# A change to a kernel

A Trainium2 kernel in raw Bass. Each change is traced through the code before it is run; then its result is given, and at the end why.

## The inputs

From the reference program:

~~~python
kernel_name = 'mk_xattn_seq_d4_seqx_r8_82c14f'
~~~

The reference program's inputs, by name, type and shape:

~~~text
x: float32 [32, 64, 128]
ctx_1024: float32 [32, 64, 128]
mask_BxSxS2_ik0: int32 [32, 64, 64]
mask_BxSxS2_if1: int32 [32, 64, 64]
mask_BxSxS_ik0: int32 [32, 64, 64]
mask_BxSxS2_ik1: int32 [32, 64, 64]
L0_xattn_sa_wq: float32 [128, 128]
L0_xattn_sa_bq: float32 [128]
L0_xattn_sa_wk: float32 [128, 128]
L0_xattn_sa_bk: float32 [128]
L0_xattn_sa_wv: float32 [128, 128]
L0_xattn_sa_bv: float32 [128]
L0_xattn_sa_wo: float32 [128, 128]
L0_xattn_sa_bo: float32 [128]
L0_xattn_ca_wq: float32 [128, 128]
L0_xattn_ca_bq: float32 [128]
L0_xattn_ca_wk: float32 [128, 128]
L0_xattn_ca_bk: float32 [128]
L0_xattn_ca_wv: float32 [128, 128]
L0_xattn_ca_bv: float32 [128]
L0_xattn_ca_wo: float32 [128, 128]
L0_xattn_ca_bo: float32 [128]
L0_xattn_ff_w1: float32 [128, 512]
L0_xattn_ff_b1: float32 [512]
L0_xattn_ff_w2: float32 [512, 128]
L0_xattn_ff_b2: float32 [128]
L0_xattn_ln1_g: float32 [128]
L0_xattn_ln1_b: float32 [128]
L0_xattn_ln2_g: float32 [128]
L0_xattn_ln2_b: float32 [128]
L0_xattn_ln3_g: float32 [128]
L0_xattn_ln3_b: float32 [128]
L1_xattn_norm1_w: float32 [128]
L1_xattn_norm2_w: float32 [128]
L1_xattn_norm3_w: float32 [128]
L1_xattn_sa_wq: float32 [128, 128]
L1_xattn_sa_wk: float32 [128, 128]
L1_xattn_sa_wv: float32 [128, 128]
L1_xattn_sa_wo: float32 [128, 128]
L1_xattn_ca_wq: float32 [128, 128]
L1_xattn_ca_wk: float32 [128, 128]
L1_xattn_ca_wv: float32 [128, 128]
L1_xattn_ca_wo: float32 [128, 128]
L1_xattn_gate_w: float32 [8, 128]
L1_xattn_exp_w1: float32 [8, 512, 128]
L1_xattn_exp_w2: float32 [8, 128, 512]
L1_xattn_sh_w1: float32 [512, 128]
L1_xattn_sh_w2: float32 [128, 512]
L2_xattn_Wq: float32 [128, 128]
L2_xattn_bq: float32 [128]
L2_xattn_Wk: float32 [128, 128]
L2_xattn_bk: float32 [128]
L2_xattn_Wv: float32 [128, 128]
L2_xattn_bv: float32 [128]
L2_xattn_Wo: float32 [128, 128]
L2_xattn_bo: float32 [128]
L2_xattn_ln_g: float32 [128]
L2_xattn_ln_b: float32 [128]
L3_xattn_W_q: float32 [128, 128]
L3_xattn_W_k: float32 [128, 128]
L3_xattn_W_v: float32 [128, 128]
L3_xattn_W_o: float32 [128, 128]
L3_xattn_w1: float32 [128, 128]
L3_xattn_b1: float32 [128]
L3_xattn_w2: float32 [128, 128]
L3_xattn_b2: float32 [128]
~~~

## The kernel

This version passes the check below. Parts that the changes do not touch are left out, as marked.

~~~python
from contextlib import ExitStack
import numpy as np
import concourse.bass as bass
from concourse import mybir
F32 = mybir.dt.float32
F32R = mybir.dt.float32r
BF16 = mybir.dt.bfloat16
I32 = mybir.dt.int32
U32 = mybir.dt.uint32
ACT = mybir.ActivationFunctionType
ALU = mybir.AluOpType
AX = mybir.AxisListType
B, S, D = 32, 64, 128
TOK = 2 * S
NP = B // 2
E, HID = 8, 512
HC = HID // 128
TILE = 512
NT = B * S // TILE
SUB = TILE // 128
NTOK = B * S
NB = (2 * NTOK + E * 127) // 128
JB = NB + 1
SPAN = (E * NTOK + E * 128) // (2 * NP)
WIDE = D + 2
NOWHERE = 1 << 20
LOOK = 8
EPS = 1e-5
NEG = -1e20
HEADS = [16, 16, 16, 16, 16, 8]
SELF = [True, False, True, False, False, False]
MASKED = [True, True, True, True, True, False]
POST = ["ln", "ln", "rms", "rms", "ln", "none"]
LN_BEFORE = [0, NP, 2 * NP, 2 * NP, 2 * NP, 3 * NP]
VECS = ["bq0", "bk0", "bq1", "bk1", "bq4", "bk4", "bv0", "bv1", "bv4",
        "g1", "b1", "g2", "b2", "n1", "n2", "n3", "gL2", "bL2", "l3b1", "l3b2"] + \
       [f"ffb1_{c}" for c in range(HC)]
VCOL = {name: n for n, name in enumerate(VECS)}
ROWS = ["g1", "b1", "g2", "b2", "g3", "b3", "gL2", "bL2", "bo0", "bo1", "bo4", "ffb2"]
ROW = {name: n for n, name in enumerate(ROWS)}
BIASED = {0: 0, 1: 1, 4: 2}
C_ID, C_J16, C_J8, C_IOTA, C_BASE = 0, 128, 132, 134, 142
C_STEP, C_UPTO, C_BLOCK = 150, 166, 230
C_O16 = C_BLOCK + JB
C_O8, C_END = C_O16 + 64, C_O16 + 96
OFF_PROJ, OFF_V, OFF_SCORE, OFF_PV, OFF_OUT, OFF_XT = 0, 1, 2, 3, 4, 5
OFF_F = 6
OFF_FY, OFF_FN, OFF_FB = 7, 8, 9
OFF_R1, OFF_R2, OFF_RP, OFF_RS = 6, 7, 8, 9
OFF_L3, OFF_ST = 7, 8
FF, RO, LAST = 1, 3, 5
STEADY = [6, 10, 10, NP, 8, 8]
LAST_OFF = OFF_FB
class Pair:
    def __init__(self, phase, i, half, parity):
        self.phase, self.i, self.p = phase, i, parity
        self.n = i + NP * phase
        self.half = half + NP // 2 * phase
def run_slots(eng, phases, slot, before=(), after=()):
    def fixed(s):
        def at(off):
            m = s - off
            if not 0 <= m < len(phases) * NP:
                return None
            i = m % NP
            return Pair(phases[m // NP], i, i // 2, i % 2)
        return at
    before, after = dict(before), dict(after)
# ... lines 69 to 79 left out
                def at(off, h=h, u=u):
                    return Pair(phase, 2 * h + (u - off), h + (u - off) // 2, (u - off) % 2)
# ... lines 82 to 86 left out
GROUPS = [[0, 1, 2, 3], [4, 5]]
def build(nc, a, out_t):
    ctx = ExitStack()
    with ctx:
        def sb(name, shape, dt=F32):
            return ctx.enter_context(nc.sbuf_tensor(name, shape, dt))
        def sem(name):
            return ctx.enter_context(nc.semaphore(name))
        cst = sb("cst", [128, C_END])
# ... lines 96 to 104 left out
        ident = cst[:, C_ID:C_ID + 128]
# ... lines 106 to 111 left out
        half_neg, eps = sb("half_neg", [128, 1]), sb("eps", [128, 1])
        zero_rows = sb("zero_rows", [32, SPAN // 32, WIDE])
        stage_x = sb("stage_x", [128, 2, TOK])
        stage_kv = sb("stage_kv", [128, 2, TOK])
        stage_m = sb("stage_m", [128, 2, 2 * S], I32)
        q_t, k_t = sb("q_t", [128, 2, TOK]), sb("k_t", [128, 2, TOK])
        k_by_j = sb("k_by_j", [128, 2, 4, TOK])
        prob = sb("prob", [128, 2, 16 * S])
        order_raw = prob[:, 1, 0:256].rearrange("p (a t) -> p a t", a=2)
        v_16 = sb("v_16", [128, 2, 2, 8, 32])
        v_8 = sb("v_8", [128, 2, 2, 4, 32])
        neg_m = sb("neg_m", [128, 2, 2, S], BF16)
        top = sb("top", [128, 2, 16])
        prob_t = sb("prob_t", [128, 2, 2, 512])
        inv = sb("inv", [128, 2, D])
        heads_t = sb("heads_t", [128, 2, TOK])
        y = sb("y", [128, 2, D])
        squares = sb("squares", [128, 2, D])
        stats = sb("stats", [128, 2, 6])
        moments = sb("moments", [128, 2, 2])
        spread = sb("spread", [128, 2, 1])
        rstd = sb("rstd", [128, 2, 1])
        normed = sb("normed", [128, 2, D])
        scaled = sb("scaled", [128, 2, D])
# ... lines 136 to 144 left out
        sorted_rows = nc.dram_tensor("sorted_rows", [E * NTOK + E * 128, WIDE], F32).ap()
        expert_out = nc.dram_tensor("expert_out", [2 * NTOK, D], F32).ap()
# ... lines 147 to 168 left out
        place_f, place = sb("place_f", [128, NP, 2]), sb("place", [128, NP, 2], U32)
        count, n_blocks, end = (sb(k, [128, E]) for k in ("count", "n_blocks", "end"))
        fills = sb("fills", [128, E, NP])
        sums = sb("sums", [128, E, E])
        past, past_n = sb("past", [128, JB, E]), sb("past_n", [128, JB, E])
        own, start, row_f, own_f = (sb(k, [128, JB]) for k in ("own", "start", "row_f", "own_f"))
        row_of, weight_of = sb("row_of", [128, JB], I32), sb("weight_of", [128, JB], I32)
        ps = ctx.enter_context(nc.psum_tensor("ps", [128, 8, 512], F32))
        B_PROJ, B_HEADS, B_OUT, B_F = 4, 5, 6, 7
        XT, FB, OUT = (slice(128 * n, 128 * n + 128) for n in range(3))
        B_SH, B_SY = (0, 1), (2, 3)
        B_XT, B_H, B_Y = (0, 1), (2, 3), (6, 7)
        loaded = {k: sem(f"loaded_{k}") for k in ("small", "x_tok", "rows", "wat", "ff", "l3", "order", "mo")}
        set_zero, set_id, set_bv, set_order, set_mm, set_bias, set_rows = (
            sem(k) for k in ("set_zero", "set_id", "set_bv", "set_order", "set_mm", "set_bias", "set_rows"))
        ld_x = [sem(f"ld_x{p}") for p in range(2)]
        ld_kv = [sem(f"ld_kv{p}") for p in range(2)]
        ld_m = [sem(f"ld_m{p}") for p in range(2)]
        proj_d, vproj_d, score_d, pt0_d, pt1_d, pv_d, out_d, xt_d = (
            sem(k) for k in ("proj_d", "vproj_d", "score_d", "pt0_d", "pt1_d", "pv_d", "out_d", "xt_d"))
        q_e, k_e, v_e, exp_d, pt0_e, pt1_e, xt_e = (
            sem(k) for k in ("q_e", "k_e", "v_e", "exp_d", "pt0_e", "pt1_e", "xt_e"))
        top_d, sub_d, inv_d, heads_d, y_d, bns_d, agg_d, spread_d, norm_d = (
            sem(k) for k in ("top_d", "sub_d", "inv_d", "heads_d", "y_d", "bns_d", "agg_d", "spread_d", "norm_d"))
        neg_d, mask_d = sem("neg_d"), sem("mask_d")
        round_d = sem("round_d")
        kj_d, rstd_d, gsc_d, res_d = (sem(k) for k in ("kj_d", "rstd_d", "gsc_d", "res_d"))
        f_h, f_r, f_acc, f_y, f_st, f_ag, f_sp, f_rs, f_nn, f_z, f_w, f_x, f_ms, f_me, f_rr, f_xn, f_back, f_xt = (
            sem(f"f_{k}") for k in ("h", "r", "acc", "y", "st", "ag", "sp", "rs", "nn", "z", "w", "x",
# ... lines 198 to 212 left out
        def v(name):
            return vec[:, VCOL[name]:VCOL[name] + 1]
        def heads(pair):
            return HEADS[pair.phase]
        def wait_apart(eng, sem_, value):
            eng.wait_ge(loaded["small"], 48)
            eng.wait_ge(sem_, value)
        def wait_pair(eng, sem_, pair, back=0, apart=False):
            if isinstance(pair.n, int) and pair.n - back < 0:
                return
            (wait_apart if apart else lambda e, *x: e.wait_ge(*x))(eng, sem_, pair.n + (1 - back))
        def wait_own(eng, sem_, pr, back=0, apart=False):
            if isinstance(pr.i, int) and pr.i - back < 0:
                return
            (wait_apart if apart else lambda e, *x: e.wait_ge(*x))(eng, sem_, pr.i + (1 - back))
        def own_ones(pair, k):
            at_ = C_O16 + 32 * k if heads(pair) == 16 else C_O8
            return cst[:, at_:at_ + 32]
        def row_buffer(pair):
            return token_rows[:, pair.i, 0, 0:D] if pair.phase == RO else normed[:, pair.p, :]
        load_at = {2 * NP + n: n for n in range(1 + E)}
        clears = 2 * NP
        def follows(at, off, phase):
            pr = at(off)
            return pr if pr is not None and pr.phase == phase else None
        block = ctx.enter_context(nc.Block())
        @block.sync
        def _(sp):
            sp.dma_start(wat[:, 0:1, :, :], a["wat"][:, 0:1, :, :]).then_inc(loaded["wat"], 16)
            sp.dma_start(vec[:, :], a["vec"]).then_inc(loaded["small"], 16)
            sp.dma_start(cst[:, :], a["cst"]).then_inc(loaded["small"], 16)
            sp.dma_start(order_raw, a["order"]).then_inc(loaded["order"], 16)
            sp.dma_start(gatew[:, :], a["gatew"]).then_inc(loaded["small"], 16)
            def load_ff():
                sp.dma_start(ffw1[:, :, :], a["ffw1"]).then_inc(loaded["ff"], 16)
                sp.dma_start(ffw2[:, :, :, :], a["ffw2"]).then_inc(loaded["ff"], 16)
            def load_expert(e):
                sp.dma_start(mow1[:, e, :], a["mow1"][:, e, :]).then_inc(loaded["mo"], 16)
                sp.dma_start(mow2[:, e, :], a["mow2"][:, e, :]).then_inc(loaded["mo"], 16)
            def load_last():
                sp.dma_start(l3w1[:, :, :], a["l3w1"]).then_inc(loaded["l3"], 16)
                sp.dma_start(l3w2[:, :, :, :], a["l3w2"]).then_inc(loaded["l3"], 16)
            masks = [a["m0"], a["m1"], a["m2"], a["m1"], a["m4"], None]
            def load(pr):
                ph, i, p = pr.phase, pr.i, pr.p
                if ph == FF + 1:
                    sp.wait_ge(f_xt, i + 1 if isinstance(i, int) else NP)
                elif ph == RO + 1:
                    sp.wait_ge(c_xt, i // 2 + 1 if isinstance(i, int) else NP // 2)
                wait_pair(sp, proj_d, pr, 2)
                if ph == 0:
                    tok = a["x_t"][bass.ds(i, 1), :, :].rearrange("a p t -> p (a t)")
# ... lines 265 to 267 left out
                src = tok if SELF[ph] else a["ctx_t"][bass.ds(i, 1), :, :].rearrange("a p t -> p (a t)")
                wait_pair(sp, vproj_d, pr, 2)
                sp.dma_start(stage_kv[:, p, :], src).then_inc(ld_kv[p], 16)
                if MASKED[ph]:
# ... lines 272 to 274 left out
            def slot(at):
                pr = at(OFF_PROJ)
                if pr is not None:
                    load(pr)
                pr = follows(at, OFF_ST, LAST)
                if pr is not None:
                    wait_own(sp, l_y, pr)
                    cols = bass.ds(pr.i * TOK, TOK)
                    sp.dma_start(out_t[:, cols], x_t[:, cols]).then_inc(stored, 16)
            def load_rows(j):
                if j >= LOOK:
                    sp.wait_ge(st_rows[j % LOOK], 16 * (j // LOOK))
                row = sp.value_load(row_of[0:1, j:j + 1], min_val=0, max_val=E * NTOK + (E - 1) * 128)
                sp.dma_start(rows_in[:, j % LOOK, :], sorted_rows[bass.ds(row, 128), :]).then_inc(ld_rows[j % LOOK], 16)
            def blocks():
                sp.wait_ge(n_t, 1)
                sp.wait_ge(sent, 16 * 2 * NP)
                for j in range(NB):
                    load_rows(j)
            def fetch(k):
                if k == 0:
                    for q in range(LOOK):
                        sp.wait_ge(st_rows[q], 16 * len(range(q, NB, LOOK)))
                sp.dma_start(got[:, 0, 2 * k:2 * k + 2, :],
                             expert_out[256 * k:256 * k + 256, :].rearrange("(i p) d -> p i d", p=128)).then_inc(got_d[k], 16)
# ... lines 300 to 307 left out
        def _(pool):
            pool.memset(v_16[:, :, :, :, :], 0.0).then_inc(set_zero, 1)
            pool.memset(v_8[:, :, :, :, :], 0.0).then_inc(set_zero, 1)
            pool.memset(half_neg[:, :], -0.5).then_inc(set_zero, 1)
            pool.memset(eps[:, :], EPS).then_inc(set_zero, 1)
            pool.memset(zero_rows[:, :, 0:D], 0.0).then_inc(set_zero, 1)
            pool.memset(zero_rows[:, :, D:D + 1].bitcast(I32), NOWHERE).then_inc(set_zero, 1)
            pool.memset(zero_rows[:, :, D + 1:WIDE], 0.0).then_inc(set_zero, 1)
            pool.iota(token_rows[:, :, :, D:D + 1].rearrange("p i n d -> p i (n d)").bitcast(I32),
                      [[128, NP], [NTOK, 2]], base=0, channel_multiplier=1).then_inc(set_zero, 1)
            pool.memset(taken[:, 0, :], 0.0).then_inc(set_zero, 1)
            pool.wait_ge(set_zero, 9)
            pool.wait_ge(loaded["small"], 48)
            def slot(at):
                pr = follows(at, OFF_FN, FF)
                if pr is not None:
                    wait_own(pool, f_sp, pr)
                    wait_own(pool, f_nn, pr, 2)
                    pool.tensor_tensor(rstd_f[:, pr.p, :], spread_f[:, pr.p, :], half_neg[:, :], ALU.pow)\
                        .then_inc(f_rs, 1)
                pr = follows(at, OFF_FB, FF)
                if pr is not None:
                    wait_own(pool, f_ms, pr)
# ... lines 331 to 336 left out
                if pr is not None:
                    p = pr.p
                    wait_own(pool, f_nn, pr)
                    wait_own(pool, f_x, pr, 2)
                    pool.tensor_tensor(z_f[:, p, :], n_f[:, p, :], rows[:, ROW["g3"], :], ALU.mult).then_inc(f_z, 1)
                    wait_own(pool, f_z, pr)
                    wait_own(pool, f_xn, pr, 2)
# ... lines 344 to 346 left out
                if pr is not None and POST[pr.phase] == "ln":
# ... lines 348 to 351 left out
                    if isinstance(pr.n, int) and pr.n == 0:
                        pool.wait_ge(loaded["rows"], 16)
                        pool.wait_ge(set_bias, 4)
                    wait_pair(pool, norm_d, pr)
                    if not (isinstance(pr.n, int) and pr.n == 0):
                        pool.wait_ge(res_d, pr.n)
                    pool.tensor_tensor(scaled[:, p, :], normed[:, p, :], g, ALU.mult).then_inc(gsc_d, 1)
                    pool.wait_ge(gsc_d, pr.i + LN_BEFORE[pr.phase] + 1)
                    pool.tensor_tensor(x_tok[:, pr.i, :], scaled[:, p, :], b, ALU.add).then_inc(res_d, 1)
# ... lines 361 to 402 left out
            def blocks():
                for j in range(NB):
                    pool.wait_ge(b_y, j + 1)
                    pool.indirect_dma_start(expert_out, bass.IndirectOffsetOnAxis(rows_in[:, j % LOOK, D:D + 1].bitcast(U32), 0),
                                            rows_out[:, j % LOOK, :], None, bounds_check=2 * NTOK - 1, oob_is_err=False)\
                        .then_inc(st_rows[j % LOOK], 16)
            def gathered(k):
                pool.wait_ge(c_y, k + 1)
                pool.tensor_tensor(x_tok[:, 2 * k:2 * k + 2, :], y2[:, k % 2, :, :],
                                   row_bias[:, 2:3, :].broadcast_to([128, 2, D]), ALU.add).then_inc(c_res, 1)
# ... lines 413 to 417 left out
        def _(pe):
            def bias_rows():
                pe.wait_ge(set_bv, 3)
                pe.wait_ge(loaded["wat"], 32)
                for ph, c in BIASED.items():
                    mm = pe.matmul(ps[:, B_OUT, c * D:(c + 1) * D], bv_cols[:, c, :], wat[:, ph, 3, :],
                                   start=True, stop=True)
                mm.then_inc(set_mm, 1)
            def bias_out():
                pe.wait_ge(set_bias, 1)
            pe.wait_ge(loaded["wat"], 16)
            pe.wait_ge(set_id, 1)
            def score_round(pr, r):
                if r == 1:
                    wait_pair(pe, round_d, pr)
                p, nj = pr.p, heads(pr) // 4
                masked = MASKED[pr.phase]
                for bank in range(2):
                    rows_g = slice(32 * (2 * bank + r), 32 * (2 * bank + r) + 32)
                    for b in range(2):
                        mm = pe.matmul(
                            ps[S * b:S * b + S, 2 * p + bank, r * nj * S:(r + 1) * nj * S].rearrange("p (h k) -> p h k", k=S),
                            q_t[rows_g, p, S * b:S * b + S], k_by_j[rows_g, p, 0:nj, S * b:S * b + S],
                            start=not masked and r == 0, stop=True, skip_group_check=True)
                return mm
            def slot(at):
# ... lines 444 to 453 left out
                if pr is not None:
                    wait_own(pe, f_r, pr)
                    for c in range(HC):
                        mm = pe.matmul(ps[:, B_F, 0:D], hid_f[:, pr.p, c, :], ffw2[:, 0, c, :], start=c == 0, stop=c == HC - 1)
                    mm.then_inc(f_acc, 1)
                pr = follows(at, OFF_L3, LAST)
                if pr is not None:
# ... lines 461 to 464 left out
                if pr is not None:
                    p, npr = pr.p, heads(pr) // 2
                    wait_pair(pe, exp_d, pr)
                    for half, done in enumerate((pt0_d, pt1_d)):
                        for k in range(npr // 2):
                            q = half * (npr // 2) + k
                            mm = pe.transpose(ps[:, 2 * p + half, k * 128:(k + 1) * 128],
                                              prob[:, p, q * 128:(q + 1) * 128], ident)
                        mm.then_inc(done, 1)
                        scored = at(OFF_SCORE)
                        if half == 0 and scored is not None:
                            score_round(scored, 1).then_inc(score_d, 1)
                pr = at(OFF_XT)
                if pr is not None:
                    wait_pair(pe, norm_d, pr)
                    done = follows(at, OFF_FB, FF)
                    if done is not None:
                        wait_own(pe, f_xn, done)
                        pe.transpose(ps[:, B_OUT, FB], xn_f[:, done.p, :], ident).then_inc(f_back, 1)
                    pe.transpose(ps[:, B_OUT, XT], row_buffer(pr), ident).then_inc(xt_d, 1)
                pr = follows(at, OFF_RP, RO)
                if pr is not None:
# ... lines 487 to 489 left out
                    else:
                        pe.wait_ge(set_order, 1)
                    wait_own(pe, r_k, pr, 1)
                    pe.wait_ge(r_lc, min(pr.i + 2, NP))
# ... lines 494 to 497 left out
                if pr is not None:
# ... lines 499 to 502 left out
                    for b in range(2):
                        for par in range(2):
                            mm = pe.matmul(ps[S * par:S * par + S, B_PROJ, 256 + 64 * b:320 + 64 * b]
                                           .rearrange("p (h d) -> p h d", d=dk),
                                           stage_kv[:, p, S * b:S * b + S], wv[:, par], start=True, stop=True,
                                           skip_group_check=True)
                    mm.then_inc(vproj_d, 1)
                pr = at(OFF_PROJ)
                if pr is not None:
                    ph, p = pr.phase, pr.p
                    pe.wait_ge(ld_x[p], 16 * (pr.half + 1))
                    pe.wait_ge(ld_kv[p], 16 * (pr.half + 1))
                    pe.matmul(ps[:, B_PROJ, 0:128], wat[:, ph, 0, :], stage_x[:, p, :], start=True, stop=True)
                    pe.matmul(ps[:, B_PROJ, 128:256], wat[:, ph, 1, :], stage_kv[:, p, :], start=True, stop=True)\
                        .then_inc(proj_d, 1)
                pr = at(OFF_SCORE)
                if pr is not None and at(OFF_PV) is None:
                    score_round(pr, 1).then_inc(score_d, 1)
                pr = at(OFF_OUT)
                if pr is not None:
                    wait_pair(pe, heads_d, pr)
                    before = at(OFF_XT)
                    if before is not None:
                        wait_pair(pe, xt_e, before)
                        before = follows(at, OFF_FB, FF)
                        if before is not None:
                            wait_own(pe, f_xt, before)
                    pe.matmul(ps[:, B_OUT, OUT], heads_t[:, pr.p, :], wat[:, pr.phase, 3, :], start=True, stop=True)\
                        .then_inc(out_d, 1)
                pr = follows(at, OFF_F, FF)
                if pr is not None:
# ... lines 534 to 538 left out
                    for c in range(HC):
                        mm = pe.matmul(ps[:, B_F, c * 128:(c + 1) * 128], ffw1[:, 0, c * 128:(c + 1) * 128], x,
                                       start=True, stop=True)
                    mm.then_inc(f_h, 1)
                pr = follows(at, OFF_F, LAST)
                if pr is not None:
# ... lines 545 to 558 left out
                if pr is not None and MASKED[pr.phase]:
# ... lines 560 to 562 left out
                    for bank in range(2):
                        for b in range(2):
                            rows_m = slice(S * (b ^ bank), S * (b ^ bank) + S)
                            mm = pe.matmul(ps[S * b:S * b + S, 2 * p + bank, :].rearrange("p (h k) -> p h k", k=S),
                                           idb[rows_m, rows_m], neg_m[rows_m, p, bank:bank + 1, :].broadcast_to([S, 8, S]),
                                           start=True, stop=False, skip_group_check=True)
                    mm.then_inc(mask_d, 1)
                pr = at(OFF_PV)
                if pr is not None:
                    p, npr = pr.p, heads(pr) // 2
                    vb = v_16 if npr == 8 else v_8
                    wait_pair(pe, v_e, pr)
                    wait_pair(pe, heads_d, pr, 1)
                    wait_pair(pe, pt0_e, pr)
                    wait_pair(pe, pt1_e, pr)
                    step = npr // 4
                    for b in range(2):
                        for k in range(step):
                            for g in range(4):
                                q = g * step + k
                                half, c = divmod(q, npr // 2)
                                mm = pe.matmul(ps[32 * g:32 * g + 32, B_HEADS, S * b:S * b + S],
                                               vb[:, p, b, q, :],
                                               prob_t[:, p, half, c * 128 + S * b:c * 128 + S * b + S],
                                               start=k == 0, stop=k == step - 1, skip_group_check=True)
                    for k in range(step):
                        for g in range(4):
                            half, c = divmod(g * step + k, npr // 2)
                            mm = pe.matmul(ps[32 * g:32 * g + 32, B_HEADS, 128:128 + TOK], own_ones(pr, k),
                                           prob_t[:, p, half, c * 128:c * 128 + TOK],
                                           start=k == 0, stop=k == step - 1, skip_group_check=True)
                    mm.then_inc(pv_d, 1)
            def count_all():
                pe.wait_ge(r_t, NP)
                pe.wait_ge(r_k, NP)
                pe.matmul(ps[:, B_F, 256:256 + E], before_in[:, 1, :], taken[:, NP, :], start=True, stop=True).then_inc(n_c, 1)
            def shared_in(t):
                if t == 0:
                    pe.wait_ge(loaded["mo"], 16 * 2 * (1 + E))
                    pe.wait_ge(pt1_e, NP * (RO + 1))
                pe.wait_ge(xt_e, NP * RO + SUB * (t + 1))
                for c in range(HC):
                    k = HC * t + c
                    if k >= 2:
                        pe.wait_ge(s_act, k - 1)
                    pe.matmul(ps[:, B_SH[k % 2], :], mow1[:, 0, c * 128:(c + 1) * 128], x_t[:, t * TILE:(t + 1) * TILE],
                              start=True, stop=True).then_inc(s_h, 1)
            def shared_out(t):
                pe.wait_ge(s_act, HC * (t + 1))
                if t >= 2:
                    pe.wait_ge(s_res, t - 1)
                for u in range(SUB):
                    for c in range(HC):
                        mm = pe.matmul(ps[:, B_SY[t % 2], u * 128:(u + 1) * 128], shared_h[:, t % 2, c, u * 128:(u + 1) * 128],
                                       mow2[:, 0, c * 128:(c + 1) * 128], start=c == 0, stop=c == HC - 1)
                mm.then_inc(s_acc, 1)
            def blocks():
                pe.wait_ge(n_t, 1)
# ... lines 621 to 623 left out
                for s in range(NB + 2):
                    j = s
                    if j < NB:
                        expert[j] = pe.value_load(weight_of[0:1, j:j + 1], min_val=1, max_val=E)
                        pe.wait_ge(ld_rows[j % LOOK], 16 * (j // LOOK + 1))
                        if j >= 2:
                            pe.wait_ge(b_xs, j - 1)
                        pe.transpose(ps[:, B_XT[j % 2], 0:128], rows_in[:, j % LOOK, 0:D], ident).then_inc(b_xt, 1)
                    j = s - 1
                    if 0 <= j < NB:
# ... lines 634 to 653 left out
            def back(k):
                pe.wait_ge(c_y, k + 1)
                if k:
                    pe.wait_ge(c_xt, k)
                for u in range(2):
                    mm = pe.transpose(ps[:, B_F, u * 128:(u + 1) * 128], y2[:, k % 2, u, :], ident)
                mm.then_inc(c_t, 1)
# ... lines 661 to 673 left out
        def _(act):
# ... lines 675 to 677 left out
            act.dma_start(x_tok[:, :, :], a["x_tok"].rearrange("i p d -> p i d")).then_inc(loaded["x_tok"], 16)
            act.wait_ge(set_zero, 2)
            biases = {0: ("bq0", "bk0"), 1: ("bq1", "bk1"), 4: ("bq4", "bk4")}
            def clear(pr):
                if isinstance(pr.i, int) and pr.i == 0 and pr.phase == 0:
                    act.wait_ge(set_zero, 7)
                n = pr.i * SPAN if pr.phase == 0 else pr.i * SPAN + NP * SPAN
                act.dma_start(sorted_rows[bass.ds(n, SPAN), :].rearrange("(p k) d -> p k d", p=32), zero_rows[:, :, :])\
                    .then_inc(set_rows, 16)
            def slot(at):
                pr = at(OFF_PROJ)
# ... lines 689 to 697 left out
                if pr is not None:
                    p = pr.p
                    w = 128 * (heads(pr) // 4)
                    wait_pair(act, pv_d, pr, 2)
                    wait_pair(act, pt0_d, pr)
                    act.activation(prob_t[:, p, 0, 0:w], ps[:, 2 * p, 0:w], ACT.Copy).then_inc(pt0_e, 1)
                pr = follows(at, OFF_FB, FF)
                if pr is not None:
                    p = pr.p
                    wait_own(act, f_rr, pr)
                    wait_own(act, f_back, pr, 2)
                    act.activation(xn_f[:, p, :], w_f[:, p, :], ACT.Copy, scale=rrms_f[:, p, :]).then_inc(f_xn, 1)
                pr = at(OFF_PV)
                if pr is not None:
                    p = pr.p
                    w = 128 * (heads(pr) // 4)
                    wait_pair(act, pt1_d, pr)
                    act.activation(prob_t[:, p, 1, 0:w], ps[:, 2 * p + 1, 0:w], ACT.Copy).then_inc(pt1_e, 1)
                pr = at(OFF_XT)
                if pr is not None:
                    ph = pr.phase
                    wait_pair(act, xt_d, pr)
                    dst, src = x_t[:, bass.ds(pr.i * TOK, TOK)], ps[:, B_OUT, XT]
                    if ph == RO:
                        wait_own(act, r_l, pr, 2)
                        act.activation(hn_t[:, pr.p, :], src, ACT.Copy, scale=v("n3")).then_inc(r_x, 1)
                    if POST[ph] == "ln":
                        g, b = {0: ("g1", "b1"), 1: ("g2", "b2"), 4: ("gL2", "bL2")}[ph]
                        act.activation(dst, src, ACT.Identity, bias=v(b), scale=v(g)).then_inc(xt_e, 1)
                    elif POST[ph] == "rms":
                        act.activation(dst, src, ACT.Copy, scale=v({2: "n2", 3: "n3"}[ph])).then_inc(xt_e, 1)
                    else:
                        act.activation(dst, src, ACT.Copy).then_inc(xt_e, 1)
                pr = follows(at, OFF_FB, FF)
                if pr is not None:
# ... lines 733 to 736 left out
                if pr is not None:
                    p = pr.p
                    wait_pair(act, proj_d, pr)
                    wait_pair(act, score_d, pr, 2)
                    for n, (dst, done) in enumerate(((q_t, q_e), (k_t, k_e))):
                        src = ps[:, B_PROJ, 128 * n:128 * n + 128]
                        if pr.phase in biases:
                            act.activation(dst[:, p, :], src, ACT.Identity, bias=v(biases[pr.phase][n])).then_inc(done, 1)
                        else:
                            act.activation(dst[:, p, :], src, ACT.Copy).then_inc(done, 1)
                pr = follows(at, OFF_F, FF)
                if pr is not None:
                    wait_own(act, f_h, pr)
                    wait_own(act, f_acc, pr, 2)
                    for c in range(HC):
                        ins = act.activation(hid_f[:, pr.p, c, :], ps[:, B_F, c * 128:(c + 1) * 128], ACT.Relu,
                                             bias=v(f"ffb1_{c}"))
                    ins.then_inc(f_r, 1)
                pr = follows(at, OFF_F, LAST)
                if pr is not None:
# ... lines 757 to 760 left out
                if pr is not None:
                    p, w = pr.p, heads(pr) * S
                    wait_pair(act, sub_d, pr)
                    act.activation(prob[:, p, 0:w], prob[:, p, 0:w], ACT.Exp,
                                   scale=float(D // heads(pr)) ** -0.5).then_inc(exp_d, 1)
                pr = at(OFF_V)
                if pr is not None:
                    p, dk = pr.p, D // heads(pr)
                    wait_pair(act, vproj_d, pr)
                    wait_pair(act, pv_d, pr, 2)
                    for par in range(2):
                        rows_p = slice(S * par, S * par + S)
                        src = ps[rows_p, B_PROJ, 256:384]
                        if dk == 8:
                            dst = v_16[rows_p, p, :, :, :].rearrange("r b (g k) c -> r (b g) (k c)", k=2)
                            dst = dst.rearrange("r bg (k c) -> r bg k c", k=2)
                            for k in range(2):
                                ins = act.activation(
                                    dst[:, :, k, 16 * k + 8 * par:16 * k + 8 * par + 8],
                                    src.rearrange("r (bg k d) -> r bg k d", k=2, d=8)[:, :, k, :], ACT.Copy)
                        else:
                            ins = act.activation(
                                v_8[rows_p, p, :, :, 16 * par:16 * par + 16].rearrange("r b q c -> r (b q) c"),
                                src.rearrange("r (bq d) -> r bq d", d=16), ACT.Copy)
                    ins.then_inc(v_e, 1)
                pr = follows(at, OFF_FN, FF)
                if pr is not None:
                    p = pr.p
                    wait_own(act, f_w, pr)
                    wait_own(act, f_rr, pr, 2)
                    act.activation(sq_f[:, p, :], w_f[:, p, :], ACT.Square, scale=D ** -0.5, accum_out=meansq_f[:, p, :])\
                        .then_inc(f_ms, 1)
                pr = follows(at, OFF_R1, RO)
# ... lines 794 to 798 left out
                if pr is not None and POST[pr.phase] != "ln":
                    p = pr.p
                    wait_pair(act, xt_d, pr, 2)
                    if POST[pr.phase] == "rms":
                        wait_pair(act, res_d, pr, 2)
                        wait_pair(act, rstd_d, pr)
                        act.activation(row_buffer(pr), y[:, p, :], ACT.Copy, scale=rstd[:, p, :]).then_inc(norm_d, 1)
                    else:
                        act.wait_ge(res_d, LAST * NP - 1 if isinstance(pr.i, int) and pr.i == 0 else LAST * NP)
                        wait_pair(act, y_d, pr)
                        act.activation(normed[:, p, :], y[:, p, :], ACT.Copy).then_inc(norm_d, 1)
            def shared(t):
                if t >= 2:
                    act.wait_ge(s_acc, t - 1)
                for c in range(HC):
                    k = HC * t + c
                    act.wait_ge(s_h, k + 1)
                    act.activation(shared_h[:, t % 2, c, :], ps[:, B_SH[k % 2], :], ACT.Silu).then_inc(s_act, 1)
# ... lines 817 to 830 left out
            def fetch(k):
                if k == 0:
                    for q in range(LOOK):
                        act.wait_ge(st_rows[q], 16 * len(range(q, NB, LOOK)))
                act.dma_start(got[:, 1, 2 * k:2 * k + 2, :],
                             expert_out[NTOK + 256 * k:NTOK + 256 * k + 256, :].rearrange("(i p) d -> p i d", p=128)).then_inc(got_d[k], 16)
            def back(k):
                act.wait_ge(c_t, k + 1)
                act.activation(x_t[:, 2 * k * TOK:(2 * k + 2) * TOK], ps[:, B_F, 0:2 * TOK], ACT.Copy).then_inc(c_xt, 1)
            drain = len(GROUPS[0]) * NP
            run_slots(act, GROUPS[0], slot, after={drain + 5: lambda: shared(0), drain + 6: lambda: shared(1)})
# ... lines 842 to 849 left out
        def _(dve):
            dve.wait_ge(loaded["small"], 48)
            dve.tensor_scalar(idb[:, :], ident, NEG, None, ALU.mult).then_inc(set_id, 1)
            for ph, c in BIASED.items():
                dve.tensor_copy(bv_cols[:, c, :], v(f"bv{ph}").broadcast_to([128, TOK])).then_inc(set_bv, 1)
            dve.wait_ge(loaded["order"], 16)
            dve.tensor_copy(before_in[:, :, :], order_raw).then_inc(set_order, 1)
            dve.wait_ge(set_order, 1)
            def residuals():
                dve.wait_ge(set_mm, 1)
                dve.wait_ge(loaded["rows"], 16)
                bo = rows[:, ROW["bo0"]:ROW["bo0"] + 3, :]
                dve.tensor_tensor(row_bias[:, :, :], ps[:, B_OUT, 0:3 * D].rearrange("p (c d) -> p c d", c=3), bo, ALU.add)\
                    .then_inc(set_bias, 1)
                dve.wait_ge(set_bias, 1)
                dve.tensor_tensor(row_bias[:, 1, :], row_bias[:, 1, :], rows[:, ROW["b1"], :], ALU.add).then_inc(set_bias, 1)
                dve.tensor_tensor(rows[:, ROW["b2"], :], rows[:, ROW["b2"], :], rows[:, ROW["ffb2"], :], ALU.add).then_inc(set_bias, 1)
                dve.wait_ge(loaded["x_tok"], 16)
                dve.tensor_tensor(x_tok[:, :, :], x_tok[:, :, :], row_bias[:, 0:1, :].broadcast_to([128, NP, D]), ALU.add)\
                    .then_inc(set_bias, 1)
                dve.wait_ge(set_bias, 4)
            def slot(at):
                pr = at(OFF_OUT)
                if pr is not None:
                    p = pr.p
                    wait_pair(dve, pv_d, pr)
                    wait_pair(dve, heads_d, pr, 2)
                    dve.reciprocal(inv[:, p, :], ps[:, B_HEADS, 128:128 + TOK]).then_inc(inv_d, 1)
                    wait_pair(dve, out_d, pr, 2)
                    wait_pair(dve, inv_d, pr)
                    dve.tensor_tensor(heads_t[:, p, :], ps[:, B_HEADS, 0:TOK], inv[:, p, :], ALU.mult)\
                        .then_inc(heads_d, 1)
                pr = at(OFF_XT)
                if pr is not None and POST[pr.phase] == "ln":
                    p = pr.p
                    wait_pair(dve, xt_d, pr, 2)
                    wait_pair(dve, rstd_d, pr)
                    wait_pair(dve, res_d, pr, 2)
                    dve.tensor_scalar(normed[:, p, :], y[:, p, :], moments[:, p, 0:1], rstd[:, p, :],
                                      ALU.subtract, ALU.mult).then_inc(norm_d, 1)
                pr = follows(at, OFF_FN, FF)
                if pr is not None:
# ... lines 892 to 894 left out
                    dve.tensor_scalar(n_f[:, p, :], y_f[:, p, :], mom_f[:, p, 0:1], rstd_f[:, p, :],
                                      ALU.subtract, ALU.mult).then_inc(f_nn, 1)
                pr = follows(at, OFF_FY, FF)
                if pr is not None:
# ... lines 899 to 904 left out
                    dve.bn_stats(stats_f[:, p, :], y_f[:, p, :]).then_inc(f_st, 1)
                    wait_own(dve, f_st, pr, apart=True)
                    dve.bn_aggr(mom_f[:, p, :], stats_f[:, p, :]).then_inc(f_ag, 1)
                    wait_own(dve, f_ag, pr)
                    dve.tensor_scalar(spread_f[:, p, :], mom_f[:, p, 1:2], EPS, None, ALU.add).then_inc(f_sp, 1)
                pr = at(OFF_SCORE)
                if pr is not None:
                    p, nh = pr.p, heads(pr)
                    sc = ps[:, 2 * p:2 * p + 2, 0:nh * S // 2].rearrange("p b (h k) -> p b h k", k=S)
                    wait_pair(dve, score_d, pr)
                    wait_pair(dve, sub_d, pr, 2)
                    dve.tensor_reduce(top[:, p, 0:nh].rearrange("p (b h) -> p b h", b=2), sc, AX.X, ALU.max).then_inc(top_d, 1)
                pr = at(OFF_PROJ)
                if pr is not None and MASKED[pr.phase]:
                    p = pr.p
                    dve.wait_ge(ld_m[p], 16 * (pr.half + 1))
                    wait_pair(dve, mask_d, pr, 2)
                    dve.tensor_scalar(neg_m[:, p, :, :], stage_m[:, p, :].rearrange("p (a k) -> p a k", a=2), 0, None, ALU.is_equal)\
# ... lines 923 to 1010 left out
            def shared(t):
                dve.wait_ge(s_acc, t + 1)
                dve.wait_ge(res_d, RES_BEFORE[RO] + SUB * (t + 1))
                dve.tensor_tensor(x_tok[:, SUB * t:SUB * t + SUB, :], ps[:, B_SY[t % 2], :].rearrange("p (s d) -> p s d", s=SUB),
                                  x_tok[:, SUB * t:SUB * t + SUB, :], ALU.add).then_inc(s_res, 1)
            def after_own(step):
                dve.wait_ge(loaded["small"], 48)
                dve.wait_ge(n_d, step)
# ... lines 1019 to 1053 left out
            def blocks():
                dve.wait_ge(n_t, 1)
                for s in range(NB + 2):
# ... lines 1057 to 1063 left out
                    if j >= 0:
# ... lines 1065 to 1067 left out
                        dve.tensor_scalar(rows_out[:, j % LOOK, :], ps[:, B_Y[j % 2], 0:D], rows_in[:, j % LOOK, D + 1:WIDE], None,
                                          ALU.mult).then_inc(b_y, 1)
            def combine(k):
                pairs = slice(2 * k, 2 * k + 2)
                dve.wait_ge(got_d[k], 32)
                if k == 0:
                    dve.wait_ge(s_res, NT)
                if k >= 2:
                    dve.wait_ge(c_t, k - 1)
                    dve.wait_ge(c_res, k - 1)
                dve.tensor_tensor(x_tok[:, pairs, :], got[:, 0, pairs, :], x_tok[:, pairs, :], ALU.add).then_inc(c_1, 1)
                dve.wait_ge(c_1, k + 1)
                dve.tensor_tensor(y2[:, k % 2, :, :], got[:, 1, pairs, :], x_tok[:, pairs, :], ALU.add).then_inc(c_y, 1)
# ... lines 1081 to 1090 left out
            run_slots(dve, GROUPS[1], slot, {s: lambda s=s: combine(s) for s in range(1, NP // 2)})
RES_BEFORE = [NP * sum(k != "none" for k in POST[:n]) for n in range(len(POST))]
def constants():
    r = np.arange(128)
    cst = np.zeros((128, C_END), np.float32)
    cst[:, C_ID:C_ID + 128] = np.eye(128)
    cst[:, C_J16:C_J16 + 4] = r[:, None] % 32 // 8 == np.arange(4)
    cst[:, C_J8:C_J8 + 2] = r[:, None] % 32 // 16 == np.arange(2)
    cst[:, C_IOTA:C_IOTA + E] = np.arange(E)
    par, col = r[:, None] // S, np.arange(32)
    for k in range(2):
        cst[:, C_O16 + 32 * k:C_O16 + 32 * k + 32] = col // 8 == 2 * k + par
    cst[:, C_O8:C_O8 + 32] = col // 16 == par
    cst[:, C_BASE:C_BASE + E] = NTOK * np.arange(E)
    cst[:, C_STEP:C_STEP + NP] = 128 * np.arange(NP)
    cst[:, C_UPTO:C_UPTO + E * E] = np.tril(np.ones((E, E))).reshape(1, -1)
    cst[:, C_BLOCK:C_BLOCK + JB] = np.arange(JB)
    order = np.stack([r[:, None] < r[None, :], np.ones((128, 128), bool)], axis=1).astype(np.float32)
    return cst, order
def both_ways(mask):
    m = mask.reshape(NP, 2, S, S)
    return np.stack([m, m[:, ::-1]], axis=3).reshape(NP, TOK, 2 * S)
def kernel(**inputs):
# ... lines 1114 to 1117 left out
    cst, order = constants()
# ... lines 1119 to 1161 left out
    for name, arr in arrays.items():
        arr = np.ascontiguousarray(arr)
        feed[f"in_{name}"] = arr
        aps[name] = nc.dram_tensor(f"in_{name}", arr.shape, mybir.dt.from_np(arr.dtype), kind="ExternalInput").ap()
    out_t = nc.dram_tensor("out_t", [D, NP * TOK], F32, kind="ExternalOutput").ap()
# ... lines 1167 to 1170 left out
~~~

## The check

Each version is built for the chip and then run in the instruction-level simulator with its race detector on. The run must end, and the outputs must be finite and agree with the reference within bounds. A version can fail by a data race, a semaphore race, a deadlock, NaN or inf, wrong values, a read of memory that it has not written, or a refusal by the build. The simulator fills memory that was never written with NaN and refuses most reads of bytes that still belong to an earlier tile.

## Change 1, to the kernel above

~~~diff
--- before.py
+++ after.py
@@ -41,8 +41,8 @@
 BIASED = {0: 0, 1: 1, 4: 2}
 C_ID, C_J16, C_J8, C_IOTA, C_BASE = 0, 128, 132, 134, 142
 C_STEP, C_UPTO, C_BLOCK = 150, 166, 230
-C_O16 = C_BLOCK + JB
-C_O8, C_END = C_O16 + 64, C_O16 + 96
+C_HALF = C_BLOCK + JB
+C_END = C_HALF + 2
 OFF_PROJ, OFF_V, OFF_SCORE, OFF_PV, OFF_OUT, OFF_XT = 0, 1, 2, 3, 4, 5
 OFF_F = 6
 OFF_FY, OFF_FN, OFF_FB = 7, 8, 9
@@ -118,12 +118,13 @@
         k_by_j = sb("k_by_j", [128, 2, 4, TOK])
         prob = sb("prob", [128, 2, 16 * S])
         order_raw = prob[:, 1, 0:256].rearrange("p (a t) -> p a t", a=2)
-        v_16 = sb("v_16", [128, 2, 2, 8, 32])
-        v_8 = sb("v_8", [128, 2, 2, 4, 32])
+        v_16 = sb("v_16", [128, 2, 2, 8, 18])
+        v_8 = sb("v_8", [128, 2, 2, 4, 34])
         neg_m = sb("neg_m", [128, 2, 2, S], BF16)
         top = sb("top", [128, 2, 16])
         prob_t = sb("prob_t", [128, 2, 2, 512])
-        inv = sb("inv", [128, 2, D])
+        inv = sb("inv", [128, 2, 16])
+        heads_q = sb("heads_q", [128, 2, D])
         heads_t = sb("heads_t", [128, 2, TOK])
         y = sb("y", [128, 2, D])
         squares = sb("squares", [128, 2, D])
@@ -176,16 +177,17 @@
         ps = ctx.enter_context(nc.psum_tensor("ps", [128, 8, 512], F32))
         B_PROJ, B_HEADS, B_OUT, B_F = 4, 5, 6, 7
         XT, FB, OUT = (slice(128 * n, 128 * n + 128) for n in range(3))
+        HT = slice(256, 384)
         B_SH, B_SY = (0, 1), (2, 3)
         B_XT, B_H, B_Y = (0, 1), (2, 3), (6, 7)
         loaded = {k: sem(f"loaded_{k}") for k in ("small", "x_tok", "rows", "wat", "ff", "l3", "order", "mo")}
-        set_zero, set_id, set_bv, set_order, set_mm, set_bias, set_rows = (
-            sem(k) for k in ("set_zero", "set_id", "set_bv", "set_order", "set_mm", "set_bias", "set_rows"))
+        set_zero, set_id, set_bv, set_order, set_mm, set_bias, set_rows, set_ones = (
+            sem(k) for k in ("set_zero", "set_id", "set_bv", "set_order", "set_mm", "set_bias", "set_rows", "set_ones"))
         ld_x = [sem(f"ld_x{p}") for p in range(2)]
         ld_kv = [sem(f"ld_kv{p}") for p in range(2)]
         ld_m = [sem(f"ld_m{p}") for p in range(2)]
-        proj_d, vproj_d, score_d, pt0_d, pt1_d, pv_d, out_d, xt_d = (
-            sem(k) for k in ("proj_d", "vproj_d", "score_d", "pt0_d", "pt1_d", "pv_d", "out_d", "xt_d"))
+        proj_d, vproj_d, score_d, pt0_d, pt1_d, pv_d, out_d, xt_d, ht_d, ht_e = (
+            sem(k) for k in ("proj_d", "vproj_d", "score_d", "pt0_d", "pt1_d", "pv_d", "out_d", "xt_d", "ht_d", "ht_e"))
         q_e, k_e, v_e, exp_d, pt0_e, pt1_e, xt_e = (
             sem(k) for k in ("q_e", "k_e", "v_e", "exp_d", "pt0_e", "pt1_e", "xt_e"))
         top_d, sub_d, inv_d, heads_d, y_d, bns_d, agg_d, spread_d, norm_d = (
@@ -225,9 +227,11 @@
             if isinstance(pr.i, int) and pr.i - back < 0:
                 return
             (wait_apart if apart else lambda e, *x: e.wait_ge(*x))(eng, sem_, pr.i + (1 - back))
-        def own_ones(pair, k):
-            at_ = C_O16 + 32 * k if heads(pair) == 16 else C_O8
-            return cst[:, at_:at_ + 32]
+        def heads_at(pair):
+            nh = heads(pair)
+            w = 2 * D // nh + 2
+            at_ = ps[:, B_HEADS, 0:nh // 2 * w].rearrange("p (q c) -> p q c", c=w)
+            return at_[:, :, 0:w - 2], at_[:, :, w - 2:w]
         def row_buffer(pair):
             return token_rows[:, pair.i, 0, 0:D] if pair.phase == RO else normed[:, pair.p, :]
         load_at = {2 * NP + n: n for n in range(1 + E)}
@@ -318,6 +322,10 @@
             pool.memset(taken[:, 0, :], 0.0).then_inc(set_zero, 1)
             pool.wait_ge(set_zero, 9)
             pool.wait_ge(loaded["small"], 48)
+            for vb, w in ((v_16, 18), (v_8, 34)):
+                q = vb.shape[3]
+                pool.tensor_copy(vb[:, :, :, :, w - 2:w].rearrange("p a b q c -> p (a b q) c"),
+                                 cst[:, C_HALF:C_HALF + 2].unsqueeze(1).broadcast_to([128, 4 * q, 2])).then_inc(set_ones, 1)
             def slot(at):
                 pr = follows(at, OFF_FN, FF)
                 if pr is not None:
@@ -474,6 +482,10 @@
                         scored = at(OFF_SCORE)
                         if half == 0 and scored is not None:
                             score_round(scored, 1).then_inc(score_d, 1)
+                pr = at(OFF_OUT)
+                if pr is not None:
+                    wait_pair(pe, heads_d, pr)
+                    pe.transpose(ps[:, B_HEADS, HT], heads_q[:, pr.p, :], ident).then_inc(ht_d, 1)
                 pr = at(OFF_XT)
                 if pr is not None:
                     wait_pair(pe, norm_d, pr)
@@ -520,7 +532,7 @@
                     score_round(pr, 1).then_inc(score_d, 1)
                 pr = at(OFF_OUT)
                 if pr is not None:
-                    wait_pair(pe, heads_d, pr)
+                    wait_pair(pe, ht_e, pr)
                     before = at(OFF_XT)
                     if before is not None:
                         wait_pair(pe, xt_e, before)
@@ -572,25 +584,18 @@
                     p, npr = pr.p, heads(pr) // 2
                     vb = v_16 if npr == 8 else v_8
                     wait_pair(pe, v_e, pr)
-                    wait_pair(pe, heads_d, pr, 1)
+                    wait_pair(pe, ht_e, pr, 1)
                     wait_pair(pe, pt0_e, pr)
                     wait_pair(pe, pt1_e, pr)
-                    step = npr // 4
-                    for b in range(2):
-                        for k in range(step):
-                            for g in range(4):
-                                q = g * step + k
-                                half, c = divmod(q, npr // 2)
-                                mm = pe.matmul(ps[32 * g:32 * g + 32, B_HEADS, S * b:S * b + S],
-                                               vb[:, p, b, q, :],
-                                               prob_t[:, p, half, c * 128 + S * b:c * 128 + S * b + S],
-                                               start=k == 0, stop=k == step - 1, skip_group_check=True)
-                    for k in range(step):
-                        for g in range(4):
-                            half, c = divmod(g * step + k, npr // 2)
-                            mm = pe.matmul(ps[32 * g:32 * g + 32, B_HEADS, 128:128 + TOK], own_ones(pr, k),
-                                           prob_t[:, p, half, c * 128:c * 128 + TOK],
-                                           start=k == 0, stop=k == step - 1, skip_group_check=True)
+                    if isinstance(pr.n, int) and pr.n == 0:
+                        pe.wait_ge(set_ones, 2)
+                    w = 2 * D // heads(pr) + 2
+                    for q in range(npr):
+                        half, c = divmod(q, npr // 2)
+                        for b in range(2):
+                            mm = pe.matmul(ps[S * b:S * b + S, B_HEADS, w * q:w * q + w],
+                                           prob_t[:, p, half, c * 128 + S * b:c * 128 + S * b + S],
+                                           vb[:, p, b, q, :], start=True, stop=True, skip_group_check=True)
                     mm.then_inc(pv_d, 1)
             def count_all():
                 pe.wait_ge(r_t, NP)
@@ -713,6 +718,11 @@
                     w = 128 * (heads(pr) // 4)
                     wait_pair(act, pt1_d, pr)
                     act.activation(prob_t[:, p, 1, 0:w], ps[:, 2 * p + 1, 0:w], ACT.Copy).then_inc(pt1_e, 1)
+                pr = at(OFF_OUT)
+                if pr is not None:
+                    wait_pair(act, ht_d, pr)
+                    wait_pair(act, out_d, pr, 2)
+                    act.activation(heads_t[:, pr.p, :], ps[:, B_HEADS, HT], ACT.Copy).then_inc(ht_e, 1)
                 pr = at(OFF_XT)
                 if pr is not None:
                     ph = pr.phase
@@ -770,18 +780,9 @@
                     wait_pair(act, pv_d, pr, 2)
                     for par in range(2):
                         rows_p = slice(S * par, S * par + S)
-                        src = ps[rows_p, B_PROJ, 256:384]
-                        if dk == 8:
-                            dst = v_16[rows_p, p, :, :, :].rearrange("r b (g k) c -> r (b g) (k c)", k=2)
-                            dst = dst.rearrange("r bg (k c) -> r bg k c", k=2)
-                            for k in range(2):
-                                ins = act.activation(
-                                    dst[:, :, k, 16 * k + 8 * par:16 * k + 8 * par + 8],
-                                    src.rearrange("r (bg k d) -> r bg k d", k=2, d=8)[:, :, k, :], ACT.Copy)
-                        else:
-                            ins = act.activation(
-                                v_8[rows_p, p, :, :, 16 * par:16 * par + 16].rearrange("r b q c -> r (b q) c"),
-                                src.rearrange("r (bq d) -> r bq d", d=16), ACT.Copy)
+                        vb = v_16 if dk == 8 else v_8
+                        ins = act.activation(vb[rows_p, p, :, :, dk * par:dk * par + dk].rearrange("r b q c -> r (b q) c"),
+                                             ps[rows_p, B_PROJ, 256:384].rearrange("r (bq d) -> r bq d", d=dk), ACT.Copy)
                     ins.then_inc(v_e, 1)
                 pr = follows(at, OFF_FN, FF)
                 if pr is not None:
@@ -874,11 +875,15 @@
                     p = pr.p
                     wait_pair(dve, pv_d, pr)
                     wait_pair(dve, heads_d, pr, 2)
-                    dve.reciprocal(inv[:, p, :], ps[:, B_HEADS, 128:128 + TOK]).then_inc(inv_d, 1)
-                    wait_pair(dve, out_d, pr, 2)
+                    nh = heads(pr)
+                    values, total = heads_at(pr)
+                    dve.reciprocal(inv[:, p, 0:nh].rearrange("p (q c) -> p q c", c=2), total).then_inc(inv_d, 1)
+                    wait_pair(dve, ht_d, pr, 2)
                     wait_pair(dve, inv_d, pr)
-                    dve.tensor_tensor(heads_t[:, p, :], ps[:, B_HEADS, 0:TOK], inv[:, p, :], ALU.mult)\
-                        .then_inc(heads_d, 1)
+                    dve.tensor_tensor(heads_q[:, p, :].rearrange("p (q c d) -> p q c d", c=2, d=D // nh),
+                                      values.rearrange("p q (c d) -> p q c d", c=2),
+                                      inv[:, p, 0:nh].rearrange("p (q c) -> p q c", c=2).unsqueeze(3)
+                                      .broadcast_to([128, nh // 2, 2, D // nh]), ALU.mult).then_inc(heads_d, 1)
                 pr = at(OFF_XT)
                 if pr is not None and POST[pr.phase] == "ln":
                     p = pr.p
@@ -1097,10 +1102,7 @@
     cst[:, C_J16:C_J16 + 4] = r[:, None] % 32 // 8 == np.arange(4)
     cst[:, C_J8:C_J8 + 2] = r[:, None] % 32 // 16 == np.arange(2)
     cst[:, C_IOTA:C_IOTA + E] = np.arange(E)
-    par, col = r[:, None] // S, np.arange(32)
-    for k in range(2):
-        cst[:, C_O16 + 32 * k:C_O16 + 32 * k + 32] = col // 8 == 2 * k + par
-    cst[:, C_O8:C_O8 + 32] = col // 16 == par
+    cst[:, C_HALF:C_HALF + 2] = r[:, None] // S == np.arange(2)
     cst[:, C_BASE:C_BASE + E] = NTOK * np.arange(E)
     cst[:, C_STEP:C_STEP + NP] = 128 * np.arange(NP)
     cst[:, C_UPTO:C_UPTO + E * E] = np.tril(np.ones((E, E))).reshape(1, -1)
~~~

### Trace

1. Hunks in order.
- Constants: `C_O16`/`C_O8` go; `C_HALF = C_BLOCK + JB` with two columns, `C_END = C_HALF + 2`.
- Buffers: `v_16` innermost 32 to 18, `v_8` 32 to 34, `inv` to [128, 2, 16], new `heads_q` [128, 2, 128].
- `HT = slice(256, 384)` in bank 5; new semaphores `set_ones`, `ht_d`, `ht_e`.
- `own_ones` is replaced by `heads_at`, which views bank 5.
- Pool: two `tensor_copy` into the last two columns of each V slot.
- PE: a transpose of `heads_q` into `HT`; OUT waits on `ht_e`; PV has its operands swapped.
- ACT: copy of `HT` into `heads_t`; V evacuation rewritten.
- DVE: reciprocal of the totals, product into `heads_q`.
- `constants()`: fills `C_HALF`.

2. Constants and sizes. NB = (4096 + 1016)//128 = 39 and JB = 40, so `C_HALF` = 270 and `C_END` = 272. The array is `np.zeros((128, C_END))`, and `r[:, None] // S == np.arange(2)` has shape [128, 2]. Column 0 is one on rows 0–63, column 1 on rows 64–127. In floats per partition: `v_16` 1024 to 576, `v_8` 512 to 544, `inv` 256 to 32, `heads_q` +256, `cst` smaller. SBUF use falls.

3. Who writes the V slots before PV reads them? The `pool.memset` calls cover both tensors whole. `pool.wait_ge(set_zero, 9)` and `pool.wait_ge(loaded["small"], 48)` precede the copies. The 48 counts three DMAs (vec, cst, gatew), so only the full sum passes. For `v_16`, strides a = 288, b = 144, q = 18 merge into 32 groups; for `v_8`, 272, 136, 34 merge into 16. The source is broadcast to [128, 4q, 2], which matches. GpSimd touches SBUF only. The ones then sit in columns 16:18 or 32:34.

4. Does ACT overwrite those ones? It writes `dk * par:dk * par + dk`: columns 0:16 for dk 8 and 0:32 for dk 16. The bytes are disjoint from the pool copies, so no order is needed between them. ACT's values follow the memsets by `act.wait_ge(set_zero, 2)`. PE reads the ones after `pe.wait_ge(set_ones, 2)` at `pr.n == 0`; PV of pair 0 is slot 3, inside the static slots since `STEADY[0]` is 6. Later PVs are later on the same PE stream. The slots are doubled by p, and both copies cover both p.

5. Is the head order kept? The V projection places `256 + 64 * b` with (h d) inside. The new source splits 128 columns as (bq d): b has 64/8 = 8 slots or 64/16 = 4 slots, matching `v_16`'s 8 and `v_8`'s 4. The old code with q = 2g + k put feature 32g + 16k + 8par + d = 16q + 8par + d. The new `heads_q` column is 16q + 8c + d. For 8 heads both are 32q + 16c + d. The opposite parity stays zero from the memset, because ACT writes only rows `S * par`.

6. PV by hand. The stationary operand `prob_t[:, p, half, c*128+S*b : +S]` is 128 by 64, the moving one is 128 by w. By lhsT.T @ rhs the output is 64 queries by w, on partitions 0–63 for b = 0 and 64–127 for b = 1. With 16 heads w = 18; q = 0 goes to columns 0:18, q = 4 gives half 1, c 0, columns 72:90, q = 7 goes to 126:144. With 8 heads w = 34, ending at 136. All stay inside the bank and below 256, so `HT` is not overlapped. Each matmul has `start=True, stop=True`; nothing accumulates. The Trainium skill's PSUM page says a first_mm clears bits over the bank and quadrants but not data, so earlier q columns survive.

7. DVE operands. `total` is [128, nh/2, 2], and `inv` is viewed the same. `values` splits into [128, q, 2, D/nh] with strides w, d, 1: three free dimensions. `inv` is broadcast on d, and `heads_q` is contiguous in (q c d). Partition 64b + query carries its own sum, so a per-row quotient is right. One tensor input is in PSUM and the other in SBUF, as the PSUM page requires of VectorE. `wait_pair(dve, inv_d, pr)` stands between write and read of `inv`; `heads_d` two back protects `inv`, and `ht_d` two back protects `heads_q`.

8. Could bank 5 have two engines at once? Chain for pair n: PV increments `pv_d`; DVE reads it twice and increments `heads_d`; PE waits `heads_d`, transposes into `HT`, increments `ht_d`; ACT reads and increments `ht_e`; PV of n + 1 starts after `wait_pair(pe, ht_e, pr, 1)`. For n = 0 the back wait is skipped, with nothing earlier in the bank. For n = 1 it waits 1, for n = 95 it waits 95. The bank is serialised over PE, DVE, PE, ACT.

9. `heads_t` now has ACT as writer. ACT waits `out_d` two back, and OUT waits `ht_e` of its pair; the old DVE wait on `out_d` moved with the write. The transpose contracts over 128 token partitions with `ident`, giving feature by token, the layout OUT used before.

10. Does the earlier PE wait make a cycle? Take slot s. PE waits `heads_d` of pair s − 4 after the probability transposes. DVE does that pair at the top of slot s, needing `pv_d` of s − 4, made by PE in slot s − 1, and `ht_d` of s − 6. ACT reaches its new block after the two `prob_t` copies, whose `pt0_d` and `pt1_d` come before the HT transpose on PE; ACT's FB copy before it waits on Pool and on an older `f_back`. ACT's exp for s − 3 was in slot s − 1. PE then needs `ht_e(s − 4)` at OUT and PV, later in the slot. Every wait points backward.

11. First trip: slot 4 has HT of pair 0 on PE, with `heads_d` ≥ 1; ACT waits `ht_d` ≥ 1; PV of pair 1 in slot 4 waits `ht_e` ≥ 1. Last trip in group 0: pair 63 in slot 67, where PV is absent, and OUT waits `ht_e` ≥ 64. Group 1 starts at n = 64, with PV waiting 64, already met. Phase 5 switches to `v_8`, whose ones came from the same initial copies.

12. Left-out parts of `slot`, `run_slots` and `load` may touch other banks; the printed uses of bank 5 are PV, HT and their readers. The printed shared and expert stages use banks 0–3, 6, 7. The three semaphores each have one incrementing engine.

13. Weighing: no fault has appeared in layout, data order, waits or operand forms. The riskiest access is the HT transpose writing the bank DVE has just read; `wait_pair(pe, heads_d, pr)` closes it, and `wait_pair(pe, ht_e, pr, 1)` closes the next overwrite. The forecast is a pass, with residual risk in unseen lines.

Verdict before the run: it passes the check (chance of passing: 85 in 100).

### Result

The version passed the check. It also gave the right result on a Trainium2 chip.

## Why change 1 passed

A near version failed with a data race:

~~~text
PsumBankConflict: PSUM bank conflict (core 0): Activation READ(ps) and the earlier PE WRITE(ps) both use PSUM bank 6, partitions 0-31, and nothing orders them: the earlier instruction is PE instruction #137 and engine Activation is only synchronized with PE instructions through #136.
Prior Instruction I-2921 :  PE Matmult wait:S[norm_d]>=1 out=[dt.float32@ps_set+3072:[[4096, 128], [1, 128]]] in=[dt.float32@cst_set:[[272, 128], [1, 128]], dt.float32@normed_set:[[256, 128], [1, 128]]] start_tensor_calc=True stop_tensor_calc=True is_transpose=True tile_size=(128, 128) tile_position=(0, 0)  update:S[xt_d]++1
[cut]
~~~

From that version to this one:

~~~diff
--- before.py
+++ after.py
@@ -177,5 +177,6 @@
         ps = ctx.enter_context(nc.psum_tensor("ps", [128, 8, 512], F32))
         B_PROJ, B_HEADS, B_OUT, B_F = 4, 5, 6, 7
-        XT, FB, OUT, HT = (slice(128 * n, 128 * n + 128) for n in range(4))
+        XT, FB, OUT = (slice(128 * n, 128 * n + 128) for n in range(3))
+        HT = slice(256, 384)
         B_SH, B_SY = (0, 1), (2, 3)
         B_XT, B_H, B_Y = (0, 1), (2, 3), (6, 7)
@@ -485,5 +486,5 @@
                 if pr is not None:
                     wait_pair(pe, heads_d, pr)
-                    pe.transpose(ps[:, B_OUT, HT], heads_q[:, pr.p, :], ident).then_inc(ht_d, 1)
+                    pe.transpose(ps[:, B_HEADS, HT], heads_q[:, pr.p, :], ident).then_inc(ht_d, 1)
                 pr = at(OFF_XT)
                 if pr is not None:
@@ -584,5 +585,5 @@
                     vb = v_16 if npr == 8 else v_8
                     wait_pair(pe, v_e, pr)
-                    wait_pair(pe, heads_d, pr, 1)
+                    wait_pair(pe, ht_e, pr, 1)
                     wait_pair(pe, pt0_e, pr)
                     wait_pair(pe, pt1_e, pr)
@@ -722,5 +723,5 @@
                     wait_pair(act, ht_d, pr)
                     wait_pair(act, out_d, pr, 2)
-                    act.activation(heads_t[:, pr.p, :], ps[:, B_OUT, HT], ACT.Copy).then_inc(ht_e, 1)
+                    act.activation(heads_t[:, pr.p, :], ps[:, B_HEADS, HT], ACT.Copy).then_inc(ht_e, 1)
                 pr = at(OFF_XT)
                 if pr is not None:
~~~

The change could most easily have broken where ACT reads the transposed heads while PE goes on writing.

The rule is the PSUM page's: two engines may not touch one bank in one quadrant at once, even in disjoint columns. The simulator enforces the same by bank and partitions.

The near version put `HT` in `B_OUT`, columns 384:512 of bank 6. ACT waited `ht_d`, and PE's next work was the XT transpose into the same bank. The message prints that write at `ps_set+3072`, which is 6 × 512: column 0 of bank 6. PE had waited only `norm_d` there, so nothing ordered it against ACT, which was synchronized through #136. The ACT instruction is cut off; it is likely the `heads_t` copy from `ps[:, B_OUT, HT]`.

Here `HT` is columns 256:384 of bank 5, so the XT transpose is in another bank. The next PE write to bank 5 is the following pair's PV, which waits `wait_pair(pe, ht_e, pr, 1)`, after ACT's read. DVE's reads come earlier: PE transposes only after `heads_d`. OUT of the earlier pair, which stands before that PV in the PE slot, already waits `wait_pair(pe, ht_e, pr)` for the same count, so keeping the old `heads_d` wait at PV with `HT` in bank 5 would still leave PV after ACT's read (not run); the move to bank 5 is what removes the reported conflict.

The trace in hindsight. The forecast was right. Step 8 decided it: it walks bank 5 through PE, DVE, PE and ACT and ends at the PV wait on `ht_e`, one pair back, which is the hazard the near version showed in bank 6. Step 11's counts hold: PV of pair 64 waits 64, and PE reaches OUT of pair 63 in slot 67. Steps 4 and 11 rested on `run_slots`, partly left out, for the slot order; step 10 did so too, and placed the exp and the source of `f_rr` on unprinted lines. The result settles those doubts for the simulator run and for the chip run reported.

To carry over. When an added transpose takes free columns of a PSUM bank, check which instruction next writes that bank on the producing engine, and that it waits for the reader's completion or the reader waits for its completion; disjoint columns do not separate them.
